# A change to a kernel

A Trainium2 kernel in raw Bass. Each change is traced through the code before it is run; then its result is given, and at the end why.

## The inputs

From the reference program:

~~~python
kernel_name = 'mk_xattn_ffn_d1_seqx_r8_7d802f'
~~~

The reference program's inputs, by name, type and shape:

~~~text
x: float32 [8, 56, 128]
ctx_768: float32 [8, 1500, 96]
L0_xattn_Wq: float32 [128, 512]
L0_xattn_Wk: float32 [96, 512]
L0_xattn_Wv: float32 [96, 512]
L0_xattn_Wout: float32 [512, 128]
L0_xattn_bout: float32 [128]
L0_ffn_clip_x: float32 [1]
L0_ffn_clip_down: float32 [1]
L0_ffn_w_gate: float32 [352, 128]
L0_ffn_w_up: float32 [352, 128]
L0_ffn_w_down: float32 [128, 352]
~~~

## The kernel

This version passes the check below. Parts that the changes do not touch are left out, as marked.

~~~python
import concourse.bass as bass
from concourse import mybir
from contextlib import ExitStack
F32 = mybir.dt.float32
F32R = mybir.dt.float32r
BF16 = mybir.dt.bfloat16
I8 = mybir.dt.int8
ACT = mybir.ActivationFunctionType
ALU = mybir.AluOpType
AX = mybir.AxisListType
B, S, D = 8, 56, 128
M, C = 1500, 96
H, DH = 8, 64
F = 352
KT = 125
T = M // KT
HQ = H * S
G = 4
GQ = HQ // G
MC = 500
NM = M // MC
CHUNKS = G * NM
PAIRS = B // 2
TOK = 2 * S
ALLTOK = B * S
# ... lines 26 to 32 left out
HP = H // 2
RING = 4
SCALE = DH ** -0.5
EPS = 1e-5
QMAX = 127.0
HALVES = [slice(0, ALLTOK // 2), slice(ALLTOK // 2, ALLTOK)]
FT = [(0, 128), (128, 128), (256, 96)]
def chunks_at(b, t):
    if t >= T - 2:
        return [(b + 2, t - (T - 2))] if b + 2 < B else []
    if b + 1 >= B:
        return []
    if b == 0:
        return [(1, c) for c in range(sum(FIRST_CHUNK_PLAN[:t]), sum(FIRST_CHUNK_PLAN[:t + 1]))]
# ... lines 47 to 53 stand in the diff
            return stack.enter_context(nc.sbuf_tensor(name, shape, dt))
        def ps(name, cols=512, dt=F32):
            return stack.enter_context(nc.psum_tensor(name, [128, cols], dt))
        def sem(name):
# ... lines 58 to 64 stand in the diff
        misc = sb("misc", [128, D + 2])
        sig127 = sb("sig127", [128, 2])
        ident_sig = [sb(f"ident_sig{k}", [128, 128]) for k in range(2)]
        x_in = sb("x_in", [TOK, PAIRS, D])
        xb = sb("xb", [TOK, PAIRS, D])
        stats = sb("stats", [TOK, PAIRS, 6])
# ... lines 71 to 73 left out
        nt = sb("nt", [TOK, PAIRS])
        minus_half = sb("minus_half", [TOK, PAIRS])
        xn = sb("xn", [TOK, PAIRS, D])
        xnT = sb("xnT", [D, ALLTOK])
        x1_now = sb("x1_now", [TOK, D])
        x1 = sb("x1", [TOK, PAIRS, D])
# ... lines 80 to 85 stand in the diff
        ctxT_hi = [sb(f"ctxT_hi{p}", [C + 1, M], F32R) for p in range(3)]
        ctxT_lo = [sb(f"ctxT_lo{p}", [C, M], F32R) for p in range(2)]
# ... lines 88 to 90 left out
        chunk_max = sb("chunk_max", [GQ, G, NM])
        maxima = [sb(f"maxima{p}", [GQ, G]) for p in range(2)]
        e_full = sb("e_full", [KT, RING, HQ])
        e_hi = sb("e_hi", [KT, RING, HQ], F32R)
        e_lo = sb("e_lo", [KT, RING, HQ], F32R)
        den_t = sb("den_t", [32, HQ])
# ... lines 97 to 102 stand in the diff
        wd_q = sb("wd_q", [D, F], BF16)
        w8 = sb("w8", [128, 6 * D + F], I8)
# ... lines 105 to 108 left out
        xmax = sb("xmax", [TOK, PAIRS])
# ... lines 110 to 126 left out
        p_m = ps("p_m", NM * 512)
        p_n = ps("p_n", NM * 512)
        p_s = [p_sw[:, 512 * i:512 * i + 512] for i in range(2)]
        p_mb = [p_m[:, 512 * i:512 * i + 512] for i in range(NM)]
        p_nb = [p_n[:, 512 * i:512 * i + 512] for i in range(NM)]
# ... lines 132 to 138 stand in the diff
        u_banks = p_mb
        xh_banks = [p_o[0], p_s[1]]
        y_banks = [p_o[0], p_o[1]]
        names = """
# ... lines 143 to 151 stand in the diff
            h8_made h1_quantised h_quantised y_made y_step out_stored""".split()
        sems = {n: sem(n) for n in names}
        s = type("Sems", (), sems)
        qk_loaded = [sem(f"qk_loaded{k}") for k in range(2)]
        first_ctxT_loaded = [sem(f"first_ctxT_loaded{k}") for k in range(NM)]
# ... lines 157 to 159 left out
        max_moved = [sem(f"max_moved{p}") for p in range(2)]
        block = stack.enter_context(nc.Block())
        def key_piece(k):
            return slice(k * MC, (k + 1) * MC)
# ... lines 164 to 172 left out
        def wait_ctxT_lo(eng, b):
            if b == 0:
                eng.wait_ge(s.first_ctxT_lo_made, NM)
            else:
                eng.wait_ge(s.ctxT_lo_made, NM * b)
# ... lines 178 to 183 left out
        def _(sp):
            def load_ctxT(b):
                sp.dma_start(ctxT_in[b % 2][:, :], ctxT_d[b, :, :]).then_inc(ctxT_loaded[b % 2], 16)
            def load_ctx(b):
                sp.dma_start(ctx_in[b % 2][:, :, :].rearrange("k t c -> k (t c)"), ctx_d[b, :, :])\
                    .then_inc(ctx_loaded[b % 2], 16)
            def move_max(b, g):
                sp.wait_ge(s.max_made, G * (b - 1) + g + 1)
# ... lines 192 to 201 stand in the diff
            load_ctxT(1)
            load_ctx(0)
# ... lines 204 to 214 stand in the diff
            sp.dma_start(wg[:, 0:2, :], wg_d[0:256, :].rearrange("(t p) h -> p t h", p=128)).then_inc(s.ffn_loaded, 16)
            sp.dma_start(wg[0:96, 2, :], wg_d[256:F, :]).then_inc(s.ffn_loaded, 16)
# ... lines 217 to 224 stand in the diff
                if b + 2 < B:
                    sp.wait_ge(s.ctx_lo_made, 3 * (b + 1))
                    load_ctx(b + 2)
                if b + 3 < B:
                    wait_ctxT_lo(sp, b + 1)
                    load_ctxT(b + 3)
            sp.wait_ge(s.y_step, 2)
            sp.dma_start(out_d[:, HALVES[0]], y[:, HALVES[0]]).then_inc(s.out_stored, 16)
            sp.wait_ge(s.out_stored, 32)
        @block.gpsimd
        def _(pool):
            pool.memset(ident[:, :], 0.0).then_inc(s.ident_made, 1)
            pool.wait_ge(s.ident_made, 1)
            pool.memset(minus_half[:, :], -0.5).then_inc(s.consts_made, 1)
            pool.wait_ge(s.consts_made, 1)
            pool.affine_select(out=ident[:, :], in_=ident[:, :], compare_op=ALU.not_equal, fill=1.0,
                               base=0, pattern=[[-1, 128]], channel_multiplier=1).then_inc(s.ident_made, 1)
            pool.wait_ge(s.ident_made, 2)
# ... lines 243 to 246 left out
            pool.tensor_tensor(rstd[:, 0:1], veps[:, 0:1], minus_half[:, 0:1], ALU.pow).then_inc(s.pow_made, 1)
            pool.wait_ge(s.pow_made, 1)
            pool.wait_ge(s.ln_step, 3)
            pool.tensor_tensor(rstd[:, 1:PAIRS], veps[:, 1:PAIRS], minus_half[:, 1:PAIRS], ALU.pow)\
# ... lines 251 to 264 stand in the diff
            pool.wait_ge(ctx_loaded[0], 16)
            pool.tensor_copy(ctx_hi[0][:, :, 0:C], ctx_in[0][:, :, :]).then_inc(s.first_ctx_hi_made, 1)
            pool.wait_ge(s.first_ctx_hi_made, 1)
            def split_q_lo(h):
                pool.wait_ge(s.q_full_made, h + 1)
                pool.tensor_tensor(q_lo[:, 1:B, h * S:(h + 1) * S],
                                   q_full[h].rearrange("p (b i) -> p b i", i=S),
                                   q_hi[0:C, 1:B, h * S:(h + 1) * S], ALU.subtract).then_inc(s.q_lo_made, 1)
                pool.wait_ge(s.q_lo_made, h + 1)
            def split_ctxT_lo(b, k):
# ... lines 275 to 277 left out
                pool.tensor_tensor(ctxT_lo[b % 2][:, key_piece(k)], ctxT_in[b % 2][:, key_piece(k)],
                                   ctxT_hi[b % 3][0:C, key_piece(k)], ALU.subtract).then_inc(s.ctxT_lo_made, 1)
# ... lines 280 to 291 left out
            for n in range(T * B):
# ... lines 293 to 311 left out
                if n == 2 * T + 6:
                    pool.wait_ge(s.misc_loaded, 16)
                    pool.tensor_tensor(xb[:, :, :], x_in[:, :, :],
                                       misc[0:TOK, 0:D].unsqueeze(1).to_broadcast([TOK, PAIRS, D]), ALU.add)\
                        .then_inc(s.xb_made, 1)
                    pool.wait_ge(s.xb_made, 1)
# ... lines 318 to 324 stand in the diff
                        .then_inc(s.pow2_made, 1)
                    pool.wait_ge(s.pow2_made, 4 * p + 1)
                    pool.tensor_tensor(nt2[:, :], rstd2[:, :], rstd2[:, :], ALU.mult).then_inc(s.pow2_made, 1)
                    pool.wait_ge(s.pow2_made, 4 * p + 2)
                    pool.tensor_scalar(nt2[:, :], nt2[:, :], veps2[:, :], 3.0, ALU.mult, ALU.subtract)\
                        .then_inc(s.pow2_made, 1)
# ... lines 331 to 337 stand in the diff
            pool.tensor_tensor(hh[0:96, 2, HALVES[1]], silu[0:96, 2, HALVES[1]], up2[:, HALVES[1]], ALU.mult)\
                .then_inc(s.last_h_made, 1)
        @block.scalar
# ... lines 341 to 348 stand in the diff
                               (p_sw, p_n)[k][:, 0:1024].rearrange("d (k c) -> d k c", k=2)[:, :, 0:2 * C], ACT.Copy)\
                    .then_inc(s.wqk_copied, 1)
# ... lines 351 to 374 stand in the diff
                act.activation(q_hi[0:C, 1:B, h * S:(h + 1) * S], q_psum.rearrange("p (b i) -> p b i", i=S), ACT.Copy)\
                    .then_inc(s.q_hi_made, 1)
                if h < FULL_HEADS:
                    act.activation(q_full[h], q_psum, ACT.Copy).then_inc(s.q_full_made, 1)
            def ctxT1_hi(k):
                if k == 0:
                    wait_ctxT_in(act, 1)
                act.activation(ctxT_hi[1][0:C, key_piece(k)], ctxT_in[1][:, key_piece(k)], ACT.Copy)\
                    .then_inc(s.ctxT1_hi_made, 1)
            for h in range(3):
                split_q(h)
# ... lines 386 to 391 stand in the diff
                    wait_ctxT_in(act, b)
                    if b >= 3:
                        act.wait_ge(s.scored, T * (b - 2))
                act.activation(ctxT_hi[b % 3][0:C, key_piece(k)], ctxT_in[b % 2][:, key_piece(k)], ACT.Copy)\
                    .then_inc(s.ctxT_hi_made, 1)
            def split_ctx_hi(b, k):
# ... lines 398 to 402 left out
                act.activation(ctx_hi[b % 2][:, tiles, 0:C], ctx_in[b % 2][:, tiles, :], ACT.Copy)\
                    .then_inc(s.ctx_hi_made, 1)
            for n in range(T * B):
# ... lines 406 to 420 left out
                else:
# ... lines 422 to 426 left out
                    if n == LO_DVE[0]:
                        act.wait_ge(s.first_max_made, G)
                    else:
                        act.wait_ge(s.lo_dve_made, lo_before(n, LO_DVE))
                    if n == T + 9:
# ... lines 432 to 439 stand in the diff
                    split_ctx_hi(b + 1, t // 3 - 1)
                if t in (4, 7, 10) and b + 2 < B:
                    split_ctxT_hi(b + 2, t // 3 - 1)
            act.wait_ge(s.clip_step, 2)
# ... lines 444 to 449 stand in the diff
                if k < 2:
                    act.activation(dst, src[:, 0:F], ACT.Copy).then_inc(s.wT_copied, 1)
                else:
# ... lines 453 to 458 stand in the diff
            others = HALVES[1]
            act.activation(x8[:, others], xh_banks[1][:, others], ACT.Copy, scale=xs[:, 2:3]).then_inc(s.x8_made, 1)
            act.wait_ge(s.xscale_made, 1)
            for k, cols in enumerate(HALVES):
                act.wait_ge(s.gate_made, k + 1)
                act.activation(silu[:, 0, cols], g0_banks[k][:, cols], ACT.Silu, scale=xscale[:, 0:1])\
# ... lines 465 to 481 left out
        def _(dve):
# ... lines 483 to 501 left out
            dve.tensor_scalar(xn[:, 0, :], x_in[:, 0, :], mv[:, 0, 0:1], rstd[:, 0:1],
                              ALU.subtract, ALU.mult).then_inc(s.xn0_made, 1)
            dve.wait_ge(s.x_loaded, 16)
            for p in range(1, PAIRS):
                last = dve.bn_stats(stats[:, p, :], x_in[:, p, :])
            last.then_inc(s.ln_step, 1)
            dve.wait_ge(s.ln_step, 1)
            for p in range(1, PAIRS):
                last = dve.bn_aggr(mv[:, p, :], stats[:, p, :])
            last.then_inc(s.ln_step, 1)
            dve.wait_ge(s.ln_step, 2)
# ... lines 513 to 532 stand in the diff
                dve.reduce_max(maxima[0][:, g:g + 1], banks[:, :, 0:MC], AX.XY).then_inc(s.first_max_made, 1)
            def split_q_lo(h):
                dve.wait_ge(s.q_hi_made, h + 1)
                heads_q = slice(h * S, (h + 1) * S)
                dve.tensor_tensor(q_lo[:, 1:B, heads_q],
                                  q_banks[h][0:C, S:ALLTOK].rearrange("p (b i) -> p b i", i=S),
                                  q_hi[0:C, 1:B, heads_q], ALU.subtract).then_inc(s.last_q_lo_made, 1)
            def chunk(b, c):
                dve.wait_ge(s.max_scored, CHUNKS * b + c + 1)
                dve.reduce_max(chunk_max[:, c // NM, c % NM:c % NM + 1], p_mb[c % NM][0:GQ, 0:MC], AX.X)\
                    .then_inc(s.chunk_max_made, 1)
# ... lines 544 to 550 stand in the diff
                dve.wait_ge(s.exp_made, 2 * n + 2)
                dve.tensor_tensor(e_lo[:, k, :], p_x[0:KT, 0:HQ], e_hi[:, k, :], ALU.subtract).then_inc(s.lo_dve_made, 1)
            def normalise(b, par, step):
                done = 5 * b
                if step == 0:
                    dve.wait_ge(s.pv_done, T * b + T)
                    dve.transpose(den_t[:, :], p_o[par][C:128, 0:HQ]).then_inc(s.norm_step, 1)
# ... lines 558 to 562 left out
                elif step == 2:
                    dve.wait_ge(s.norm_step, done + 4)
                    dve.transpose(inv[:, :], inv_t[:, :].unsqueeze(2).to_broadcast([C, HQ // 32, 32]))\
# ... lines 566 to 572 stand in the diff
                step = norm_half
                n_blocks = HQ // 64
                halves = [(k, slice(k * (HQ // 2), (k + 1) * (HQ // 2)), slice(k * n_blocks, (k + 1) * n_blocks),
                           slice(k * (H // 2), (k + 1) * (H // 2))) for k in range(2)]
                def columns(k, cols, blocks, heads):
                    dve.transpose(den_t[:, cols], p_o[1][C:128, cols]).then_inc(step[k], 1)
# ... lines 579 to 584 left out
                def rows(k, cols, blocks, heads):
# ... lines 586 to 588 left out
                def scale(first, n_heads):
# ... lines 590 to 653 left out
            for b in range(B):
# ... lines 655 to 657 left out
                for t in range(T):
# ... lines 659 to 670 left out
                    if b == 1 and t == 8:
                        dve.wait_ge(s.clip_exp, 1)
                        dve.tensor_scalar(sig127[:, :], sig127[:, :], 1.0, QMAX, ALU.add, ALU.mult)\
                            .then_inc(s.clip_step, 1)
                    if b == 1 and t == 9:
                        dve.wait_ge(s.clip_step, 1)
# ... lines 677 to 708 stand in the diff
                .then_inc(s.xh_made, 1)
            dve.tensor_copy(x1[:, PAIRS - 1, :], p_x[0:TOK, 0:D]).then_inc(s.x1_kept, 1)
            dve.wait_ge(s.xmax_spread, 1)
            dve.reduce_max(xs[:, 1:2], p_mb[0][:, 0:TOK], AX.X).then_inc(s.xmax_step, 1)
            dve.wait_ge(s.xmax_step, 6)
            dve.reciprocal(xs[:, 2:3], xs[:, 1:2]).then_inc(s.xmax_step, 1)
            own, others = HALVES
            dve.wait_ge(s.xmax_step, 7)
            dve.wait_ge(s.xhT_made, 1)
            dve.tensor_scalar(x8[:, own], xh_banks[0][:, own], xs[:, 2:3], None, ALU.mult).then_inc(s.xmax_step, 1)
            dve.wait_ge(s.xmax_step, 8)
            dve.tensor_copy(xq[:, own], x8[:, own]).then_inc(s.x_quantised, 1)
            dve.tensor_scalar(xscale[:, :], wscale[:, 0:6], xs[:, 1:2], None, ALU.mult).then_inc(s.xscale_made, 1)
# ... lines 722 to 729 left out
            def largest(k, f):
                fn = FT[f][1]
                dve.reduce_max(hh[0:fn, 1, ALLTOK + k:ALLTOK + k + 1], hh[0:fn, f, 0:ALLTOK], AX.X,
                               apply_absolute_value=True).then_inc(s.h_step, 1)
# ... lines 734 to 757 left out
            dve.tensor_tensor(hs[:, 0:1], hs[:, 1:2], wscale[:, 6:7], ALU.mult).then_inc(s.y_step, 1)
            dve.wait_ge(s.y_step, 1)
            for k, cols in enumerate(HALVES):
                dve.wait_ge(s.y_made, k + 1)
                dve.scalar_tensor_tensor(y[:, cols], y_banks[k][:, 0:ALLTOK // 2], hs[:, 0:1], x1T[:, cols],
                                         ALU.mult, ALU.add).then_inc(s.y_step, 1)
        @block.tensor
        def _(pe):
            def busy(n, bank):
                for _ in range(n):
                    pe.matmul(bank[:, :], filler[:, :].to_broadcast([128, 128]),
                              filler[:, :].to_broadcast([128, 512]), start=True, stop=True)
            pe.wait_ge(s.filler_made, 1)
# ... lines 771 to 786 stand in the diff
                if g >= 2:
                    pe.wait_ge(s.first_max_made, g - 1)
                for k in range(NM):
                    if g == 1 and k == 0:
                        pe.wait_ge(s.wqk_copied, 2)
# ... lines 792 to 802 stand in the diff
                g, k = c // NM, c % NM
                if g == 0:
                    wait_ctxT_hi(pe, b, k)
                if b == 1 and k == 0:
                    pe.wait_ge(s.q_hi_made, 2 * g + 2)
                if b == 1 and c < 3:
                    pe.wait_ge(s.last_q_lo_made, c + 2)
# ... lines 810 to 812 left out
                pe.matmul(p_mb[k][0:GQ, 0:MC], q_hi[0:C, b, g * GQ:(g + 1) * GQ],
                          ctxT_hi[b % 3][0:C, key_piece(k)], start=True, stop=True).then_inc(s.max_scored, 1)
            def scores(n):
# ... lines 816 to 829 left out
                if t == 0:
                    pe.wait_ge(max_moved[b % 2], 16 * G * (b // 2 + 1))
                pe.matmul(o, ctxT_hi[b % 3][:, keys], q_hi[:, b, :], start=False, stop=True).then_inc(s.scored, 1)
            def weighted(n):
                b, t = divmod(n, T)
                k, o = n % RING, p_o[b % 2]
                if t == 0:
                    if b == 1:
# ... lines 838 to 844 stand in the diff
                if t % THIRD_T == 0:
                    pe.wait_ge(s.ctx_lo_made, 3 * b + t // THIRD_T + 1)
                pe.wait_ge(s.exp_made, 2 * n + 1)
                pe.matmul(o[:, 0:HQ], ctx_hi[b % 2][:, t, :], e_hi[:, k, :], start=(t == 0), stop=False,
# ... lines 849 to 855 left out
                pe.matmul(o[:, 0:HQ], ctx_hi[b % 2][:, t, :], e_lo[:, k, :], start=False, stop=(t == T - 1),
                          skip_group_check=True).then_inc(s.pv_done, 1)
            def project(p):
                pe.wait_ge(s.attn_made, 2 * p + 2)
                for h in range(H):
# ... lines 861 to 869 stand in the diff
                    last = pe.matmul(p_x[0:TOK, 0:D], attn[:, h, :, :].rearrange("c b i -> c (b i)"), wvo[:, h % 2, h // 2, :],
                                     start=False, stop=(h == H - 1))
                last.then_inc(s.projected, 1)
            def weights_vo():
                pe.wait_ge(s.vo_loaded, 32)
                pe.wait_ge(s.attn_made, 1)
                pe.wait_ge(s.lo_dve_made, lo_before(T + 9, LO_DVE))
                for j in range(HP):
                    for k, bank in enumerate((p_o[0], p_x)):
                        rows = slice(k * DH, (k + 1) * DH)
                        last = pe.matmul(bank[0:C, j * D:(j + 1) * D], wvT[rows, j, :], wout[rows, j, :],
                                         start=True, stop=True)
                last.then_inc(s.wvo_made, 1)
            def transpose_weights(k):
                o = p_mb[k].bitcast(BF16)
                for f, (f0, fn) in enumerate(FT):
                    if k < 2:
                        last = pe.transpose(o[:, f0:f0 + fn], (wg_q, wu_q)[k][0:fn, f, :], ident16[0:fn, 0:fn])
                    else:
                        last = pe.transpose(o[0:fn, f * D:(f + 1) * D], wd_q[:, f0:f0 + fn], ident16[:, :])
# ... lines 890 to 896 stand in the diff
                elif h < 6:
                    pe.wait_ge(s.first_max_made, G - 1)
                else:
# ... lines 900 to 907 stand in the diff
                    pe.wait_ge(s.wqk_copied, g // 2 + 1)
                for k in range(2):
                    last = pe.matmul(first_q[g][:, k * S:(k + 1) * S], wqk[:, k, g, :], xnT[:, 0:S], start=True, stop=True)
# ... lines 911 to 917 stand in the diff
            last.then_inc(s.xnT_made, 1)
            first_max_chunks(2)
            query(0)
            query(1)
# ... lines 922 to 932 stand in the diff
                    pe.wait_ge(s.q_lo_made, FULL_HEADS)
                    pe.wait_ge(s.last_q_lo_made, H - FULL_HEADS)
                    pe.wait_ge(s.minus_copied, 32)
# ... lines 936 to 957 stand in the diff
            pe.wait_ge(s.sig_spread, 2)
# ... lines 959 to 972 stand in the diff
            pe.wait_ge(s.x1T_copied, 1)
# ... lines 974 to 986 left out
            for k in (1, 0):
                last = pe.matmul(u2_banks[k][0:96, HALVES[k]], wuT[:, 256:F], xq[:, HALVES[k]], start=True, stop=True)
# ... lines 989 to 997 left out
            for f, (f0, fn) in enumerate(FT):
# ... lines 999 to 1002 left out
                for k, cols in enumerate(HALVES):
                    last = pe.matmul(y_banks[k][:, 0:ALLTOK // 2], wdT[0:fn, f, :], hq[0:fn, f, cols],
# ... lines 1005 to 1014 left out
def newton_one(dve, r, t, v, step, n):
    dve.scalar_tensor_tensor(t, r, r, v, ALU.mult, ALU.mult).then_inc(step, 1)
    dve.wait_ge(step, n + 1)
    dve.scalar_tensor_tensor(r, t, 3.0, r, ALU.subtract, ALU.mult).then_inc(step, 1)
    dve.wait_ge(step, n + 2)
def kernel(x, ctx_768, L0_xattn_Wq, L0_xattn_Wk, L0_xattn_Wv, L0_xattn_Wout, L0_xattn_bout,
# ... lines 1021 to 1024 left out
    a = {k: np.asarray(v) for k, v in locals().items() if k not in ("np", "bacc", "run_bass_kernel_spmd")}
    ctx = a["ctx_768"]
    arrays = {
# ... lines 1028 to 1035 stand in the diff
                                  np.broadcast_to(a["L0_ffn_clip_x"][None], (128, 1)),
                                  np.broadcast_to(a["L0_ffn_clip_down"][None], (128, 1))], axis=1),
        "wg_d": a["L0_ffn_w_gate"], "wu_d": a["L0_ffn_w_up"], "wd_d": a["L0_ffn_w_down"],
    }
    arrays = {k: np.ascontiguousarray(v) for k, v in arrays.items()}
    nc = bacc.Bacc("TRN2", target_bir_lowering=False, num_devices=1)
    args = [nc.dram_tensor(k, v.shape, mybir.dt.from_np(v.dtype), kind="ExternalInput").ap() for k, v in arrays.items()]
    out = nc.dram_tensor("out_d", (D, ALLTOK), F32, kind="ExternalOutput").ap()
# ... lines 1044 to 1047 left out
~~~

## The check

Each version is built for the chip and then run in the instruction-level simulator with its race detector on. The run must end, and the outputs must be finite and agree with the reference within bounds. A version can fail by a data race, a semaphore race, a deadlock, NaN or inf, wrong values, a read of memory that it has not written, or a refusal by the build. The simulator fills memory that was never written with NaN and refuses most reads of bytes that still belong to an earlier tile.

## Change 1, to the kernel above

~~~diff
--- before.py
+++ after.py
@@ -47,7 +47,7 @@
     return [(b + 1, t + 2)]
 def lo_before(n, tiles):
     return len(tiles) * (n // T) + sum(t < n % T for t in tiles)
-def program(nc, x_d, ctxT_d, ctx_d, wqT_d, wkT_d, wvT_d, wout_d, misc_d, wg_d, wu_d, wd_d, out_d):
+def program(nc, x_d, ctxT_d, ctx_d, wqkT_d, wvT_d, wout_d, misc_d, wg_d, wu_d, wd_d, out_d):
     stack = ExitStack()
     with stack:
         def sb(name, shape, dt=F32):
@@ -58,7 +58,7 @@
             return stack.enter_context(nc.semaphore(name))
         ident = sb("ident", [128, 128])
         ident16 = sb("ident16", [128, 128], BF16)
-        wqT, wkT = sb("wqT", [2 * DH, HP, D]), sb("wkT", [2 * DH, HP, C])
+        wqkT = sb("wqkT", [2 * DH, HP, D + C])
         wvT, wout = sb("wvT", [2 * DH, HP, C]), sb("wout", [2 * DH, HP, D])
         wqk = sb("wqk", [D, 2, HP, C])
         wvo = sb("wvo", [C, 2, HP, D])
@@ -80,6 +80,9 @@
         xh = sb("xh", [TOK, PAIRS, D])
         stats2, mv2 = sb("stats2", [TOK, 6]), sb("mv2", [TOK, 2])
         veps2, rstd2, nt2 = sb("veps2", [TOK, 1]), sb("rstd2", [TOK, 1]), sb("nt2", [TOK, 1])
+        late_stats, late_mv = sb("late_stats", [TOK, 6]), sb("late_mv", [TOK, 2])
+        late_veps, late_rstd, late_nt = sb("late_veps", [TOK, 1]), sb("late_rstd", [TOK, 1]), sb("late_nt", [TOK, 1])
+        late_x, late_max = sb("late_x", [TOK, D]), sb("late_max", [TOK, 1])
         q_hi = sb("q_hi", [C + 1, B, HQ], F32R)
         q_lo = sb("q_lo", [C, B, HQ], F32R)
         ctxT_in = [sb(f"ctxT_in{p}", [C, M]) for p in range(2)]
@@ -97,6 +100,7 @@
         inv_t = sb("inv_t", [C, HQ // 32])
         inv = sb("inv", [C, HQ])
         attn = sb("attn", [C, H, 2, S])
+        attn_late = sb("attn_late", [C, H, 2, S])
         wg, wu = sb("wg", [128, 3, D]), sb("wu", [128, 3, D])
         wd = sb("wd", [D, F])
         wg_q, wu_q = sb("wg_q", [128, 3, D], BF16), sb("wu_q", [128, 3, D], BF16)
@@ -132,7 +136,7 @@
         p_o, p_x = p_nb[0:2], p_nb[2]
         q_banks = [p_s[0], p_s[1], p_s[0], p_s[1], p_mb[0], p_mb[1], p_mb[2], p_o[1]]
         qk_banks = [p_s, p_nb[0:2]]
-        first_q = [p_s[0][0:C, 0:GQ], p_s[1][0:C, 0:GQ], p_x[0:C, 0:GQ], p_x[0:C, GQ:2 * GQ]]
+        first_q = [p_s[0][0:C, 0:GQ]] + [p_x[0:C, g * GQ:(g + 1) * GQ] for g in range(G - 1)]
         g_banks = [p_s[0], p_s[1], p_x]
         g0_banks = [p_s[0], p_o[1]]
         u2_banks = [p_mb[2], p_o[0]]
@@ -143,9 +147,9 @@
             x0_loaded x_loaded vo_loaded misc_loaded ffn_loaded filler_made warm_made ident_made consts_made ones_made minus_made minus_copied
             ln_step ln0_step pow_made xn_made xnT_made xnT_copied wqk_made wqk_copied wvo_made wvo_copied clip_exp clip_step
             first_q_made first_q_hi_made first_q_full_made ctxT0_hi_made ctxT0_rest_made ctxT1_hi_made first_ctxT_lo_made first_ctx_hi_made
-            first_q_lo_made first_chunk_made first_max_made xn0_made shift_made xb_made q_made q_hi_made q_full_made q_lo_made last_q_lo_made row_made ctxT_hi_made ctxT_lo_made ctx_hi_made ctx_lo_made
+            first_q_lo_made first_max_made xn0_made shift_made xb_made q_made q_hi_made q_full_made q_lo_made last_q_lo_made row_made ctxT_hi_made ctxT_lo_made ctx_hi_made ctx_lo_made
             max_scored chunk_max_made max_made scored exp_made lo_made lo_dve_made pv_done norm_step attn_made last_attn_made
-            projected x1_made x1_kept ln2_step veps2_made pow2_made x_centred xh_made
+            projected x1_made x1_kept ln2_step veps2_made pow2_made x_centred xh_made late_projected late_kept late_step late_veps_made late_pow late_xh_made
             w_step w_quantised sig_spread wT_made wT_copied
             xhT_made x1T_made x1T_copied xmax3_step xmax_step xmax_spread xscale_made x8_made x_quantised
             gate_made up_made up2_made silu_made h_made last_h_made h_step hmax_ready hmax_spread hs_made
@@ -192,10 +196,8 @@
                 sp.dma_start(q_hi[C:C + 1, b, g * GQ:(g + 1) * GQ].bitcast(F32),
                              maxima[b % 2][:, g:g + 1]).then_inc(max_moved[b % 2], 16)
             sp.dma_start(x_in[:, 0, :], x_d[:, 0, :]).then_inc(s.x0_loaded, 16)
-            sp.dma_start(wqT[:, 0:2, :], wqT_d[:, 0:2, :]).then_inc(qk_loaded[0], 16)
-            sp.dma_start(wqT[:, 2:HP, :], wqT_d[:, 2:HP, :]).then_inc(qk_loaded[1], 16)
-            sp.dma_start(x_in[:, 1:PAIRS, :], x_d[:, 1:PAIRS, :]).then_inc(s.x_loaded, 16)
-            sp.wait_ge(qk_loaded[0], 32)
+            sp.dma_start(wqkT[:, 2:HP, :], wqkT_d[:, 2:HP, :]).then_inc(qk_loaded[1], 16)
+            sp.wait_ge(s.x0_loaded, 16)
             for k in range(NM):
                 sp.dma_start(ctxT_in[0][:, key_piece(k)], ctxT_d[0, :, key_piece(k)]).then_inc(first_ctxT_loaded[k], 16)
             sp.wait_ge(first_ctxT_loaded[0], 16)
@@ -204,11 +206,13 @@
             sp.wait_ge(s.minus_made, 1)
             for p in range(1, 3):
                 sp.dma_start(ctxT_hi[p][C:C + 1, :].bitcast(F32), ctxT_hi[0][C:C + 1, :].bitcast(F32)).then_inc(s.minus_copied, 16)
-            for g in range(G - 1):
+            for g in range(G - 2):
                 sp.wait_ge(s.first_max_made, g + 1)
                 sp.dma_start(q_hi[C:C + 1, 0, g * GQ:(g + 1) * GQ].bitcast(F32), maxima[0][:, g:g + 1])\
                     .then_inc(max_moved[0], 16)
+            wait_ctxT_lo(sp, 0)
             load_ctx(1)
+            load_ctxT(2)
             sp.dma_start(wvT[:, :, :], wvT_d).then_inc(s.vo_loaded, 16)
             sp.dma_start(wout[:, :, :], wout_d).then_inc(s.vo_loaded, 16)
             sp.dma_start(misc[:, :], misc_d).then_inc(s.misc_loaded, 16)
@@ -217,8 +221,6 @@
             sp.dma_start(wu[:, 0:2, :], wu_d[0:256, :].rearrange("(t p) h -> p t h", p=128)).then_inc(s.ffn_loaded, 16)
             sp.dma_start(wu[0:96, 2, :], wu_d[256:F, :]).then_inc(s.ffn_loaded, 16)
             sp.dma_start(wd[:, :], wd_d).then_inc(s.ffn_loaded, 16)
-            wait_ctxT_lo(sp, 0)
-            load_ctxT(2)
             for b in range(B - 1):
                 for g in range(G):
                     move_max(b + 1, g)
@@ -251,14 +253,12 @@
                 .then_inc(s.pow_made, 1)
             pool.wait_ge(s.pow_made, 2)
             pool.wait_ge(s.shift_made, 1)
-            pool.wait_ge(first_ctxT_loaded[2], 16)
-            pool.tensor_copy(ctxT_hi[0][0:C, key_piece(2)], ctxT_in[0][:, key_piece(2)]).then_inc(s.ctxT0_rest_made, 1)
             pool.wait_ge(s.ctxT0_hi_made, 1)
             pool.wait_ge(s.ctxT0_rest_made, 2)
             for k in range(NM):
                 pool.tensor_tensor(ctxT_lo[0][:, key_piece(k)], ctxT_in[0][:, key_piece(k)], ctxT_hi[0][0:C, key_piece(k)],
                                    ALU.subtract).then_inc(s.first_ctxT_lo_made, 1)
-            pool.wait_ge(s.first_q_full_made, 3)
+            pool.wait_ge(s.first_q_full_made, 2)
             pool.tensor_tensor(q_lo[:, 0, :], e_full[0:C, 0, :], q_hi[0:C, 0, :], ALU.subtract)\
                 .then_inc(s.first_q_lo_made, 1)
             pool.wait_ge(s.first_q_lo_made, 1)
@@ -318,7 +318,7 @@
                 if n == 3 * T + 10:
                     pool.tensor_copy(ident16[:, :], ident[:, :]).then_inc(s.ident_made, 1)
                     pool.wait_ge(s.ident_made, 3)
-                if b % 2 and b >= 3 and t == 2:
+                if b in (3, 5) and t == 2:
                     p = (b - 3) // 2
                     pool.wait_ge(s.veps2_made, p + 1)
                     pool.tensor_tensor(rstd2[:, :], veps2[:, :], minus_half[:, 0:1], ALU.pow)\
@@ -331,7 +331,17 @@
                     pool.wait_ge(s.pow2_made, 4 * p + 3)
                     pool.tensor_tensor(rstd2[:, :], nt2[:, :], rstd2[:, :], ALU.mult).then_inc(s.pow2_made, 1)
                     pool.wait_ge(s.pow2_made, 4 * p + 4)
-            pool.wait_ge(s.veps2_made, PAIRS)
+            pool.wait_ge(s.late_veps_made, 1)
+            pool.tensor_tensor(late_rstd[:, :], late_veps[:, :], minus_half[:, 0:1], ALU.pow).then_inc(s.late_pow, 1)
+            pool.wait_ge(s.late_pow, 1)
+            pool.tensor_tensor(late_nt[:, :], late_rstd[:, :], late_rstd[:, :], ALU.mult).then_inc(s.late_pow, 1)
+            pool.wait_ge(s.late_pow, 2)
+            pool.tensor_scalar(late_nt[:, :], late_nt[:, :], late_veps[:, :], 3.0, ALU.mult, ALU.subtract)\
+                .then_inc(s.late_pow, 1)
+            pool.wait_ge(s.late_pow, 3)
+            pool.tensor_tensor(late_rstd[:, :], late_nt[:, :], late_rstd[:, :], ALU.mult).then_inc(s.late_pow, 1)
+            pool.wait_ge(s.late_pow, 4)
+            pool.wait_ge(s.veps2_made, PAIRS - 1)
             pool.tensor_tensor(rstd2[:, :], veps2[:, :], minus_half[:, 0:1], ALU.pow).then_inc(s.pow2_made, 1)
             pool.wait_ge(s.silu_made, 3)
             pool.wait_ge(s.up2_made, 1)
@@ -341,8 +351,8 @@
         def _(act):
             act.wait_ge(s.warm_made, 1)
             act.activation(warm[:, :], warm[:, :], ACT.Exp)
-            act.dma_start(wkT[:, 0:2, :], wkT_d[:, 0:2, :]).then_inc(qk_loaded[0], 16)
-            act.dma_start(wkT[:, 2:HP, :], wkT_d[:, 2:HP, :]).then_inc(qk_loaded[1], 16)
+            act.dma_start(wqkT[:, 0:2, :], wqkT_d[:, 0:2, :]).then_inc(qk_loaded[0], 16)
+            act.dma_start(x_in[:, 1:PAIRS, :], x_d[:, 1:PAIRS, :]).then_inc(s.x_loaded, 16)
             for k in range(2):
                 act.wait_ge(s.wqk_made, k + 1)
                 act.activation(wqk[:, :, 2 * k:2 * k + 2, :].rearrange("d k j c -> d k (j c)"),
@@ -351,24 +361,21 @@
                 if k == 0:
                     act.wait_ge(s.xnT_made, 1)
                     act.activation(xnT[:, 0:TOK], p_mb[2][:, 0:TOK], ACT.Copy, scale=-0.5).then_inc(s.xnT_copied, 1)
-            for g in range(2):
-                act.wait_ge(s.first_q_made, g + 1)
-                act.activation(q_hi[0:C, 0, g * GQ:(g + 1) * GQ], first_q[g], ACT.Copy).then_inc(s.first_q_hi_made, 1)
+            act.wait_ge(s.first_q_made, 1)
+            act.activation(q_hi[0:C, 0, 0:GQ], first_q[0], ACT.Copy).then_inc(s.first_q_hi_made, 1)
             act.wait_ge(s.first_q_made, G)
-            act.activation(q_hi[0:C, 0, 2 * GQ:HQ], p_x[0:C, 0:2 * GQ], ACT.Copy).then_inc(s.first_q_hi_made, 2)
-            act.activation(e_full[0:C, 0, 2 * GQ:HQ], p_x[0:C, 0:2 * GQ], ACT.Copy).then_inc(s.first_q_full_made, 1)
-            for g in range(2):
-                act.activation(e_full[0:C, 0, g * GQ:(g + 1) * GQ], first_q[g], ACT.Copy)\
-                    .then_inc(s.first_q_full_made, 1)
+            act.activation(q_hi[0:C, 0, GQ:HQ], p_x[0:C, 0:3 * GQ], ACT.Copy).then_inc(s.first_q_hi_made, 3)
+            act.activation(e_full[0:C, 0, GQ:HQ], p_x[0:C, 0:3 * GQ], ACT.Copy).then_inc(s.first_q_full_made, 1)
             act.wait_ge(s.shift_made, 1)
             for p in range(1, PAIRS):
                 act.activation(xn[:, p, :], x_in[:, p, :], ACT.Identity, bias=nt[:, p:p + 1], scale=rstd[:, p:p + 1])\
                     .then_inc(s.xn_made, 1)
+            act.activation(e_full[0:C, 0, 0:GQ], first_q[0], ACT.Copy).then_inc(s.first_q_full_made, 1)
             act.wait_ge(s.xnT_made, 2)
             act.activation(xnT[:, TOK:ALLTOK], p_s[1][:, 0:ALLTOK - TOK], ACT.Copy, scale=-0.5).then_inc(s.xnT_copied, 1)
             def row_copy():
                 act.wait_ge(s.row_made, 1)
-                act.activation(q_hi[C:C + 1, 0, 3 * GQ:HQ], p_o[0][C:C + 1, 3 * GQ:HQ], ACT.Copy).then_inc(max_moved[0], 16)
+                act.activation(q_hi[C:C + 1, 0, 2 * GQ:HQ], p_o[0][C:C + 1, 2 * GQ:HQ], ACT.Copy).then_inc(max_moved[0], 32)
             def split_q(h):
                 q_psum = q_banks[h][0:C, S:ALLTOK]
                 act.wait_ge(s.q_made, h + 1)
@@ -386,6 +393,7 @@
             split_q(3)
             row_copy()
             split_q(4)
+            split_q(5)
             ctxT1_hi(0)
             def split_ctxT_hi(b, k):
                 if k == 0:
@@ -432,8 +440,6 @@
                         act.wait_ge(s.wvo_copied, 2)
                     act.activation(p_x[0:KT, 0:HQ], p_s[n % 2][0:KT, 0:HQ], ACT.Exp, scale=SCALE)\
                         .then_inc(s.exp_made, 1)
-                if n == 0:
-                    split_q(5)
                 if b == 0 and t < 2:
                     ctxT1_hi(t + 1)
                 if t in (3, 6) and b + 1 < B:
@@ -444,6 +450,8 @@
             for k in range(2):
                 act.activation(ident_sig[k][:, :], ident[:, :], ACT.Copy, scale=sig127[:, k:k + 1])\
                     .then_inc(s.sig_spread, 1)
+            act.wait_ge(s.late_projected, 1)
+            act.activation(x1[:, PAIRS - 2, :], p_o[0][0:TOK, 0:D], ACT.Copy).then_inc(s.late_kept, 1)
             for k, dst in enumerate((wgT[:, :], wuT[:, :], wdT[:, :, :])):
                 src = p_mb[k].bitcast(BF16)
                 act.wait_ge(s.wT_made, k + 1)
@@ -453,6 +461,9 @@
                     act.activation(dst[:, 0:2, :], src[:, 0:2 * D].rearrange("p (f n) -> p f n", n=D), ACT.Copy)
                     act.activation(dst[0:96, 2, :], src[0:96, 2 * D:3 * D], ACT.Copy).then_inc(s.wT_copied, 1)
             act.activation(warm[:, :], sig127[0:1, :], ACT.Silu)
+            act.wait_ge(s.late_step, 3)
+            act.wait_ge(s.late_pow, 4)
+            act.activation(xh[:, PAIRS - 2, :], late_x[:, :], ACT.Copy, scale=late_rstd[:, :]).then_inc(s.late_xh_made, 1)
             act.wait_ge(s.x1T_made, 1)
             act.activation(x1T[:, :], p_s[0][:, 0:ALLTOK], ACT.Copy).then_inc(s.x1T_copied, 1)
             act.wait_ge(s.xmax_step, 7)
@@ -513,20 +524,14 @@
             dve.tensor_scalar(veps[:, 1:PAIRS], mv[:, 1:PAIRS, 1], EPS, None, ALU.add).then_inc(s.ln_step, 1)
             dve.wait_ge(first_ctxT_loaded[0], 16)
             dve.tensor_copy(ctxT_hi[0][0:C, key_piece(0)], ctxT_in[0][:, key_piece(0)]).then_inc(s.ctxT0_hi_made, 1)
-            dve.wait_ge(first_ctxT_loaded[1], 16)
-            dve.tensor_copy(ctxT_hi[0][0:C, key_piece(1)], ctxT_in[0][:, key_piece(1)]).then_inc(s.ctxT0_rest_made, 1)
-            def first_chunk(k):
-                dve.wait_ge(s.max_scored, k + 1)
-                dve.reduce_max(chunk_max[:, 0, k:k + 1], p_mb[k][0:GQ, 0:MC], AX.X).then_inc(s.first_chunk_made, 1)
+            for k in range(1, NM):
+                dve.wait_ge(first_ctxT_loaded[k], 16)
+                dve.tensor_copy(ctxT_hi[0][0:C, key_piece(k)], ctxT_in[0][:, key_piece(k)]).then_inc(s.ctxT0_rest_made, 1)
             dve.wait_ge(s.ln_step, 3)
             dve.wait_ge(s.pow_made, 2)
             newton(dve, rstd[:, 1:PAIRS], nt[:, 1:PAIRS], veps[:, 1:PAIRS], s.ln_step, 3)
             dve.scalar_tensor_tensor(nt[:, 1:PAIRS], mv[:, 1:PAIRS, 0], -1.0, rstd[:, 1:PAIRS], ALU.mult, ALU.mult)\
                 .then_inc(s.shift_made, 1)
-            for k in range(NM):
-                first_chunk(k)
-            dve.wait_ge(s.first_chunk_made, NM)
-            dve.reduce_max(maxima[0][:, 0:1], chunk_max[:, 0, :], AX.X).then_inc(s.first_max_made, 1)
             def first_max(g):
                 dve.wait_ge(s.max_scored, NM * (g + 1))
                 banks = (p_m, p_n)[g % 2][0:GQ, :].rearrange("p (k c) -> p k c", k=NM)
@@ -544,7 +549,7 @@
             def group(b, g):
                 dve.wait_ge(s.chunk_max_made, CHUNKS * (b - 1) + NM * g + NM)
                 dve.reduce_max(maxima[b % 2][:, g:g + 1], chunk_max[:, g, :], AX.X).then_inc(s.max_made, 1)
-            for g in range(1, G):
+            for g in range(G):
                 first_max(g)
             def e_lo_from_psum(n):
                 k = n % RING
@@ -566,7 +571,8 @@
                         .then_inc(s.norm_step, 1)
                 else:
                     dve.wait_ge(s.norm_step, done + 5)
-                    dve.tensor_tensor(attn[:, :, par, :], p_o[par][0:C, 0:HQ].rearrange("p (h i) -> p h i", i=S),
+                    pair = attn_late if b in (4, 5) else attn
+                    dve.tensor_tensor(pair[:, :, par, :], p_o[par][0:C, 0:HQ].rearrange("p (h i) -> p h i", i=S),
                                       inv[:, :].rearrange("p (h i) -> p h i", i=S), ALU.mult)\
                         .then_inc(s.attn_made, 1)
             def normalise_last():
@@ -677,32 +683,50 @@
                         dve.reciprocal(sig127[:, :], sig127[:, :]).then_inc(s.clip_step, 1)
                     if 3 <= t <= 6 and b:
                         normalise(b - 1, (b - 1) % 2, t - 3)
-                    if b % 2 == 0 and b and t >= T - 3:
+                    if b in (2, 4) and t >= T - 3:
                         for step in ((0,), (1,), (2, 3))[t - (T - 3)]:
                             residual((b - 2) // 2, step)
-                    if b % 2 and b >= 3 and t == 9:
+                    if b in (3, 5) and t == 9:
                         layernorm2((b - 3) // 2)
                     if b == B - 1 and t % 2:
                         quantise_weights(t // 2)
             e_lo_from_psum(T * B - 1)
-            dve.reduce_max(xmax[:, 0:3], xh[:, 0:3, :], AX.X, apply_absolute_value=True).then_inc(s.xmax3_step, 1)
+            dve.reduce_max(xmax[:, 0:2], xh[:, 0:2, :], AX.X, apply_absolute_value=True).then_inc(s.xmax3_step, 1)
             dve.wait_ge(s.xmax3_step, 1)
-            dve.reduce_max(xmax[:, 2:3], xmax[:, 0:3], AX.X).then_inc(s.xmax_step, 1)
+            dve.reduce_max(xmax[:, 2:3], xmax[:, 0:2], AX.X).then_inc(s.xmax_step, 1)
             normalise_last()
-            dve.wait_ge(s.projected, PAIRS)
+            late = PAIRS - 2
+            dve.wait_ge(s.late_kept, 1)
+            dve.bn_stats(late_stats[:, :], x1[:, late, :]).then_inc(s.late_step, 1)
+            dve.wait_ge(s.late_step, 1)
+            dve.bn_aggr(late_mv[:, :], late_stats[:, :]).then_inc(s.late_step, 1)
+            dve.wait_ge(s.late_step, 2)
+            dve.tensor_scalar(late_veps[:, :], late_mv[:, 1:2], EPS, None, ALU.add).then_inc(s.late_veps_made, 1)
+            dve.tensor_scalar(late_x[:, :], x1[:, late, :], late_mv[:, 0:1], -0.5, ALU.subtract, ALU.mult)\
+                .then_inc(s.late_step, 1)
+            dve.wait_ge(s.late_step, 3)
+            dve.reduce_max(late_max[:, :], late_x[:, :], AX.X, apply_absolute_value=True).then_inc(s.late_step, 1)
+            dve.wait_ge(s.late_step, 4)
+            dve.tensor_scalar(late_max[:, :], late_max[:, :], -1.0, None, ALU.mult).then_inc(s.late_step, 1)
+            dve.wait_ge(s.projected, PAIRS - 1)
             dve.bn_stats(stats2[:, :], p_x[0:TOK, 0:D]).then_inc(s.ln2_step, 1)
-            dve.wait_ge(s.ln2_step, 2 * PAIRS - 1)
+            dve.wait_ge(s.ln2_step, 2 * PAIRS - 3)
             dve.bn_aggr(mv2[:, :], stats2[:, :]).then_inc(s.ln2_step, 1)
-            dve.wait_ge(s.ln2_step, 2 * PAIRS)
+            dve.wait_ge(s.ln2_step, 2 * PAIRS - 2)
             dve.tensor_scalar(veps2[:, :], mv2[:, 1:2], EPS, None, ALU.add).then_inc(s.veps2_made, 1)
             dve.tensor_scalar(x1_now[:, :], p_x[0:TOK, 0:D], mv2[:, 0:1], None, ALU.subtract).then_inc(s.xmax_step, 1)
             dve.wait_ge(s.xmax_step, 2)
             dve.reduce_max(xmax1[:, :], x1_now[:, :], AX.X, apply_absolute_value=True).then_inc(s.xmax_step, 1)
             dve.wait_ge(s.xmax_step, 3)
             dve.tensor_scalar(xmax1[:, :], xmax1[:, :], -0.5, None, ALU.mult).then_inc(s.xmax_step, 1)
-            dve.wait_ge(s.pow2_made, 4 * (PAIRS - 1) + 1)
-            newton_one(dve, rstd2[:, :], nt2[:, :], veps2[:, :], s.ln2_step, 2 * PAIRS)
+            dve.wait_ge(s.late_pow, 4)
+            dve.wait_ge(s.late_step, 5)
+            dve.scalar_tensor_tensor(xmax[:, 2:3], late_max[:, :], late_rstd[:, :], xmax[:, 2:3], ALU.mult, ALU.max)\
+                .then_inc(s.late_step, 1)
+            dve.wait_ge(s.pow2_made, 4 * (PAIRS - 2) + 1)
+            newton_one(dve, rstd2[:, :], nt2[:, :], veps2[:, :], s.ln2_step, 2 * (PAIRS - 1))
             dve.wait_ge(s.xmax_step, 4)
+            dve.wait_ge(s.late_step, 6)
             dve.scalar_tensor_tensor(xmax[:, 3:4], xmax1[:, :], rstd2[:, :], xmax[:, 2:3], ALU.mult, ALU.max)\
                 .then_inc(s.xmax_step, 1)
             dve.tensor_scalar(xh[:, PAIRS - 1, :], x1_now[:, :], rstd2[:, :], -0.5, ALU.mult, ALU.mult)\
@@ -771,16 +795,17 @@
             busy(6, p_x)
             for j in range(HP):
                 if j % 2 == 0:
-                    pe.wait_ge(qk_loaded[j // 2], 32)
+                    pe.wait_ge(qk_loaded[j // 2], 16)
                 for k in range(2):
                     rows = slice(k * DH, (k + 1) * DH)
-                    last = pe.matmul(qk_banks[j // 2][k][:, (j % 2) * C:(j % 2 + 1) * C], wqT[rows, j, :], wkT[rows, j, :],
+                    last = pe.matmul(qk_banks[j // 2][k][:, (j % 2) * C:(j % 2 + 1) * C], wqkT[rows, j, 0:D], wqkT[rows, j, D:D + C],
                                      start=True, stop=True)
                 if j % 2:
                     last.then_inc(s.wqk_made, 1)
-            pe.wait_ge(s.ident_made, 2)
-            pe.wait_ge(s.xn0_made, 1)
-            pe.transpose(p_mb[2][:, 0:TOK], xn[:, 0, :], ident[0:TOK, 0:TOK]).then_inc(s.xnT_made, 1)
+                if j == 2:
+                    pe.wait_ge(s.ident_made, 2)
+                    pe.wait_ge(s.xn0_made, 1)
+                    pe.transpose(p_mb[2][:, 0:TOK], xn[:, 0, :], ident[0:TOK, 0:TOK]).then_inc(s.xnT_made, 1)
             busy(2, p_x)
             def first_max_chunks(g):
                 pe.wait_ge(s.first_q_hi_made, g + 1)
@@ -792,11 +817,7 @@
                     if g == 1 and k == 2:
                         pe.wait_ge(s.first_q_full_made, 1)
                     if g == 0:
-                        if k == 2:
-                            busy(3, p_nb[1])
                         wait_ctxT_hi(pe, 0, k)
-                    if g == 2:
-                        pe.wait_ge(s.first_chunk_made, NM)
                     pe.matmul((p_mb, p_nb)[g % 2][k][0:GQ, 0:MC], q_hi[0:C, 0, g * GQ:(g + 1) * GQ],
                               ctxT_hi[0][0:C, key_piece(k)], start=True, stop=True).then_inc(s.max_scored, 1)
             def max_chunk(b, c):
@@ -838,7 +859,7 @@
                         pe.wait_ge(s.last_q_lo_made, H - FULL_HEADS)
                     elif b >= 2:
                         pe.wait_ge(s.attn_made, b - 1)
-                    if b % 2 and b > 2:
+                    if b in (3, 5):
                         pe.wait_ge(s.x1_made, (b - 1) // 2)
                     if b == 2:
                         pe.wait_ge(s.wvo_copied, 2)
@@ -861,9 +882,16 @@
                     last = pe.matmul(p_o[1][0:TOK, 0:D], attn[:, h, :, :].rearrange("c b i -> c (b i)"), wvo[:, h % 2, h // 2, :],
                                      start=(h == 0), stop=(h == H - 1))
                 last.then_inc(s.projected, 1)
+            def project_late(p):
+                pe.wait_ge(s.attn_made, B - 1)
+                pe.matmul(p_o[0][0:TOK, 0:D], ident[0:TOK, 0:TOK], xb[:, p, :], start=True, stop=False)
+                for h in range(H):
+                    last = pe.matmul(p_o[0][0:TOK, 0:D], attn_late[:, h, :, :].rearrange("c b i -> c (b i)"),
+                                     wvo[:, h % 2, h // 2, :], start=False, stop=(h == H - 1))
+                last.then_inc(s.late_projected, 1)
             def project_last(p):
                 pe.wait_ge(s.lo_dve_made, len(LO_DVE) * B)
-                pe.wait_ge(s.x1_made, p)
+                pe.wait_ge(s.x1_made, PAIRS - 2)
                 pe.matmul(p_x[0:TOK, 0:D], ident[0:TOK, 0:TOK], xb[:, p, :], start=True, stop=False)
                 for h in range(H):
                     pe.wait_ge(s.last_attn_made, min(1 + h // 2, 3))
@@ -890,7 +918,7 @@
                 last.then_inc(s.wT_made, 1)
             def query(h):
                 if h < 2:
-                    pe.wait_ge(s.first_q_full_made, 3)
+                    pe.wait_ge(s.first_q_full_made, 2)
                     pe.wait_ge(s.xnT_copied, 2)
                 elif h < 4:
                     pe.wait_ge(s.q_full_made, h - 1)
@@ -900,8 +928,9 @@
                     pe.wait_ge(s.first_max_made, G)
                 pe.matmul(q_banks[h][0:C, S:ALLTOK], wqk[:, h % 2, h // 2, :], xnT[:, S:ALLTOK], start=True, stop=True)\
                     .then_inc(s.q_made, 1)
-            def row():
-                return pe.matmul(p_o[0][C:C + 1, 3 * GQ:HQ], maxima[0][:, G - 1:G], ident[0:GQ, 0:GQ], start=True, stop=True)
+            def row(g):
+                return pe.matmul(p_o[0][C:C + 1, g * GQ:(g + 1) * GQ], maxima[0][:, g:g + 1], ident[0:GQ, 0:GQ],
+                                 start=True, stop=True)
             pe.wait_ge(s.xnT_copied, 1)
             for g in range(G):
                 if g % 2 == 0:
@@ -911,7 +940,7 @@
                 last.then_inc(s.first_q_made, 1)
             first_max_chunks(0)
             first_max_chunks(1)
-            pe.wait_ge(s.first_q_full_made, 3)
+            busy(3, p_s[1])
             for p in range(1, PAIRS):
                 pe.wait_ge(s.xn_made, p)
                 last = pe.transpose(p_s[1][:, (p - 1) * TOK:p * TOK], xn[:, p, :], ident[0:TOK, 0:TOK])
@@ -922,11 +951,13 @@
             first_max_chunks(3)
             query(2)
             query(3)
+            row(2)
             query(4)
             pe.wait_ge(s.ones_made, 2)
             pe.wait_ge(s.minus_made, 1)
             pe.wait_ge(s.first_max_made, G)
-            row().then_inc(s.row_made, 1)
+            row(3).then_inc(s.row_made, 1)
+            query(5)
             for n in range(T * B):
                 b, t = divmod(n, T)
                 if n == T:
@@ -936,22 +967,24 @@
                 scores(n)
                 for nb, c in chunks_at(b, t):
                     max_chunk(nb, c)
-                if b % 2 == 0 and b and t == 8:
+                if b in (2, 4) and t == 8:
                     project((b - 2) // 2)
-                if b == 0 and t < 3:
-                    query(5 + t)
+                if b == 0 and t < 2:
+                    query(6 + t)
                 if b == 1 and t == 9:
                     weights_vo()
                 if n >= LAG:
                     weighted(n - LAG)
             for n in range(T * B - LAG, T * B):
                 weighted(n)
+            project_late(PAIRS - 2)
             pe.wait_ge(s.w_quantised, 7)
             for k in range(3):
                 transpose_weights(k)
-            pe.wait_ge(s.xh_made, PAIRS - 1)
-            pe.wait_ge(s.x1_kept, PAIRS - 1)
-            for p in range(PAIRS - 1):
+            pe.wait_ge(s.xh_made, PAIRS - 2)
+            pe.wait_ge(s.x1_kept, PAIRS - 2)
+            pe.wait_ge(s.late_kept, 1)
+            for p in range(PAIRS - 2):
                 pe.transpose(xh_banks[p // 2][:, p * TOK:(p + 1) * TOK], xh[:, p, :], ident[0:TOK, 0:TOK])
                 pe.transpose(p_s[0][:, p * TOK:(p + 1) * TOK], x1[:, p, :], ident[0:TOK, 0:TOK])
             pe.wait_ge(s.wT_copied, 3)
@@ -959,14 +992,20 @@
             busy(1, p_mb[1])
             busy(3, p_mb[1])
             project_last(PAIRS - 1)
-            busy(10, p_mb[1])
+            busy(4, p_mb[1])
+            p = PAIRS - 2
+            pe.wait_ge(s.late_kept, 1)
+            pe.transpose(p_s[0][:, p * TOK:(p + 1) * TOK], x1[:, p, :], ident[0:TOK, 0:TOK])
+            pe.wait_ge(s.late_xh_made, 1)
+            pe.transpose(xh_banks[1][:, p * TOK:(p + 1) * TOK], xh[:, p, :], ident[0:TOK, 0:TOK])
+            busy(2, p_mb[1])
             pe.wait_ge(s.xmax_step, 5)
             pe.matmul(p_mb[0][:, 0:TOK], xmax[:, 3:4].to_broadcast([TOK, 128]), ident_sig[0][0:TOK, 0:TOK],
                       start=True, stop=True).then_inc(s.xmax_spread, 1)
-            pe.wait_ge(s.xh_made, PAIRS)
+            pe.wait_ge(s.xh_made, PAIRS - 1)
             pe.transpose(xh_banks[1][:, (PAIRS - 1) * TOK:PAIRS * TOK], xh[:, PAIRS - 1, :], ident[0:TOK, 0:TOK])\
                 .then_inc(s.xhT_made, 1)
-            pe.wait_ge(s.x1_kept, PAIRS)
+            pe.wait_ge(s.x1_kept, PAIRS - 1)
             pe.transpose(p_s[0][:, (PAIRS - 1) * TOK:PAIRS * TOK], x1[:, PAIRS - 1, :], ident[0:TOK, 0:TOK])\
                 .then_inc(s.x1T_made, 1)
             busy(6, p_mb[1])
@@ -1028,8 +1067,9 @@
         "x_in_d": a["x"].reshape(PAIRS, TOK, D).transpose(1, 0, 2),
         "ctxT_d": ctx.transpose(0, 2, 1),
         "ctx_d": ctx.reshape(B, T, KT, C).transpose(0, 2, 1, 3).reshape(B, KT, T * C),
-        "wqT_d": a["L0_xattn_Wq"].reshape(D, HP, 2, DH).transpose(2, 3, 1, 0).reshape(2 * DH, HP, D),
-        "wkT_d": a["L0_xattn_Wk"].reshape(C, HP, 2, DH).transpose(2, 3, 1, 0).reshape(2 * DH, HP, C),
+        "wqkT_d": np.concatenate([a["L0_xattn_Wq"].reshape(D, HP, 2, DH).transpose(2, 3, 1, 0),
+                                  a["L0_xattn_Wk"].reshape(C, HP, 2, DH).transpose(2, 3, 1, 0)],
+                                 axis=3).reshape(2 * DH, HP, D + C),
         "wvT_d": a["L0_xattn_Wv"].reshape(C, HP, 2, DH).transpose(2, 3, 1, 0).reshape(2 * DH, HP, C),
         "wout_d": a["L0_xattn_Wout"].reshape(HP, 2, DH, D).transpose(1, 2, 0, 3).reshape(2 * DH, HP, D),
         "misc_d": np.concatenate([np.broadcast_to(a["L0_xattn_bout"][None], (128, D)),
~~~

### Trace

1. Hunks, in order.
- Signature and buffers: `wqT`/`wkT` become `wqkT`. New buffers are `late_*` and `attn_late`.
- `first_q`: group 0 stays in `p_s[0]`, groups 1 to 3 now lie in `p_x`.
- Semaphores: `first_chunk_made` goes; `late_projected late_kept late_step late_veps_made late_pow late_xh_made` arrive.
- SP: fewer waits before the ctxT pieces, two maxima moved by DMA instead of three, `load_ctxT(2)` earlier.
- GpSimd: the copy of piece 2 goes, `first_q_full_made` 3 becomes 2, and the late Newton chain is added.
- ACT: weight and x loads, merged first-query copies, `row_copy` over `2 * GQ:HQ` with +32, `split_q(5)` before the loop, `late_kept` copy, late `xh`.
- DVE: pieces 1 and 2 of ctxT, `first_max` for all four groups, `attn_late`, late statistics.
- PE: combined weights, transpose at `j == 2`, `row(g)`, `query(5)` earlier, `project_late`, reordered tail transposes.
- Host: `wqkT_d` is concatenated.

2. Weights. Each half is now one DMA, so `pe.wait_ge(qk_loaded[j // 2], 16)` matches one +16. `wqkT[rows, j, 0:D]` is the query part and `D:D + C` the key part. The host concatenates shapes (2, DH, HP, D) and (2, DH, HP, C) on axis 3, giving [128, 4, 224]. Both operands start on the same partition. This closes.

3. First queries. PE writes `p_s[0]` for g=0 after `wqk_copied` 1, and `p_x` columns 0:336 for g=1..3. ACT raises `first_q_hi_made` by 1, then waits `first_q_made` G and adds 3, total 4. `first_max_chunks(g)` waits g+1, so g=1 needs the second copy. Chunk (1,2) overwrites `p_x` after `first_q_full_made` 1, which follows both ACT reads of `p_x`. `query(0)` overwrites `p_s[0]` after `first_q_full_made` 2, raised by the last `e_full` copy. `busy(3, p_s[1])` follows `wqk_copied` 2 on PE. These close.

4. ctxT piece counts. DVE alone now raises `ctxT0_rest_made` twice; GpSimd waits for 2 before the low parts. The lines of `wait_ctxT_hi` are left out, but 2 increments remain. SP's `load_ctxT(2)` follows `wait_ctxT_lo(sp, 0)`, which waits `first_ctxT_lo_made` 3, so `ctxT_in[0]` is free.

5. First maxima, by hand. `first_max(g)` waits `max_scored` 3(g+1) and reads `(p_m, p_n)[g % 2][0:GQ, :]`, with GQ = 448/4 = 112. Thus g=0 reads p_m at 3, g=1 reads p_n at 6, g=2 reads p_m at 9, g=3 reads p_n at 12. PE reuses the banks after `pe.wait_ge(s.first_max_made, g - 1)`: g=2 waits 1, g=3 waits 2. The removed `first_chunk_made` wait is covered by that wait for 1.

6. The row matmuls. After `first_max_chunks(3)` PE runs `query(2)`, `query(3)`, `row(2)`, `query(4)`, then `pe.wait_ge(s.first_max_made, G)` and `row(3)`. Is `row(2)` ordered after the DVE work it touches?
It reads `maxima[0][:, 2:3]`, written by `first_max(2)`, whose increment makes `first_max_made` 3. It writes `p_o[0][C:C + 1, 224:336]`. Since `p_o = p_nb[0:2]`, that is bank 0 of `p_n`, partition 96.

7. The waits before `row(2)`. `first_max_chunks(3)` gave `first_max_made` >= 2. `query(2)` and `query(3)` take the `h < 4` branch and wait only `q_full_made` 1 and 2. The branch with `first_max_made, G - 1` belongs to h=4 and 5, issued after `row(2)`. Could ACT carry the order? `q_full_made` 2 comes from `split_q(1)`, which waits `q_made` 2 from `query(1)`. ACT's earlier DVE wait is `shift_made`, which precedes every `first_max`. `row_copy` waits on `row_made`, later still. Nothing there leads back to `first_max_made` 3 or 4.

8. First conflict: PE's read of `maxima[0][:, 2:3]` against DVE's write in `first_max(2)`. Only 2 is guaranteed, and 3 is needed.
Second conflict: `first_max(3)` reads `p_n` partitions 0..111, columns 0..499 of all three banks. That includes partition 96, columns 224..335 of bank 0, which `row(2)` overwrites. The chunk of group 3 was written there by the PE just before, so DVE must read it afterwards, and PE needs `first_max_made` 4 before overwriting. It holds 2. The Trainium skill's PSUM page says the hardware does not arbitrate two engines on one bank and quadrant, and semaphores must guard it; partition 96 is in quadrant 3 for both. The former `row()` stood behind `pe.wait_ge(s.first_max_made, G)`; only `row(3)` does now.

9. Remaining start-up. SP moves g=0,1 with 16 each, and `row_copy` adds 32, giving 64 as `16 * G` requires. `query(5)` writes `p_mb[1]` after all of `first_max_made`, so that is ordered. ACT's order `split_q(3)`, `row_copy`, `split_q(4)`, `split_q(5)` has no cycle with PE, since `row(3)` waits on DVE only.

10. Late pair. `attn_late` takes b=4,5. `project_late` waits `attn_made` 7, so both halves exist and `normalise(6)` has finished with `p_o[0]`. ACT copies to `x1` and raises `late_kept`; PE waits it before transposing into `p_o[0]`. Then `x1_made` has 2 increments, `project_last` waits 2, and `projected` reaches 3.

11. Late arithmetic. `late_step` reaches 3 with `late_x`, 4 with the maximum, 5 with its negation, 6 with the merge. `late_rstd` ends as r(r²v − 3), near −2/σ, and `late_x` carries −0.5, so `xh` is right; the negated maximum times the negative `late_rstd` is positive. `late_pow` reaches 4, and `pow2_made` 4·2+1 = 9 matches two full Newton passes plus one. No cycle appears: DVE waits `late_kept`, which needs only `attn_made` 7 and earlier ACT work.

12. Weighing. The missing order at `row(2)` is in the dependency graph on every schedule, comes early, and has two independent conflicts. A lucky timing could leave values right, as the maximum only shifts a softmax, but the race detector checks order. The late section closes where its lines are printed. The forecast is a data race between PE's `row(2)` and DVE's `first_max(2)`/`first_max(3)`.

Verdict before the run: it fails with a data race (chance of passing: 6 in 100).

### Result

The version failed with a data race.

~~~text
RaceCondition: Single-core race (core 0)
READ(maxima0) without proper synchronization with prior op WRITE(maxima0) which is DVE instruction #28, but this READ is only synchronized with DVE instructions through #27.
Prior Instruction I-1153 : DVE TensorReduce wait:S[max_scored]>=9 out=[dt.float32@maxima0_set+2:[[4, 112], [1, 1]]] in=[dt.float32@p_m_set:[[1536, 112], [512, 3], [1, 500]]] op=AluOpType.max axis=AxisListType.XY  update:S[first_max_made]++1
Current Instruction I-1801 :  PE Matmult out=[dt.float32@p_n_set+147680:[[1536, 1], [1, 112]]] in=[dt.float32@ident_set:[[128, 112], [1, 112]], dt.float32@maxima0_set+2:[[4, 112], [1, 1]]] start_tensor_calc=True stop_tensor_calc=True tile_size=(128, 32) tile_position=(0, 96) 
~~~

## Trying a fix

Steps 6 to 8 already found this fault. The message's READ is `row(2)` (I-1801) of `maxima0_set+2`; its WRITE is `first_max(2)` (I-1153, DVE #28, `max_scored` >= 9). PE is synchronized only through #27. `row(2)` belongs behind `pe.wait_ge(s.first_max_made, G)`, which also covers step 8's bank conflict.

~~~diff
--- before.py
+++ after.py
@@ -952,9 +952,9 @@
             query(2)
             query(3)
-            row(2)
             query(4)
             pe.wait_ge(s.ones_made, 2)
             pe.wait_ge(s.minus_made, 1)
             pe.wait_ge(s.first_max_made, G)
+            row(2)
             row(3).then_inc(s.row_made, 1)
             query(5)
~~~

Behind the wait for 4, both DVE operations in question have finished: `first_max(2)` has written the column and `first_max(3)` has read `p_n`. The two row matmuls write disjoint columns, and `row_made` on the later one covers both, so `row_copy` stays ordered. No count or buffer changes, and DVE needs neither row to reach 4, so no cycle arises. The main risk is a later fault in the late pair or in left-out lines. Chance of passing: 85 in 100.

The patched version passed the check.

The run confirms that the order now suffices in the simulator, though the patched version was not run on a chip. The patch cures the fault: the output of `row(2)` needs the wait for `G`; its input needs only `first_max_made` 3, which that wait covers. The patch adds no wait. It gives up issuing `row(2)` ahead of `query(4)`. Moving that wait above `row(2)` would also serve, but would hold `query(4)` back with it. The message names the `maxima` read alone; no run tested the bank conflict separately.

## Why change 1 failed

The deciding rule, that engines run in parallel and need a semaphore between them, is in the Trainium skill's architecture overview. Before the change the single `row()` stood behind the wait for `G`, so both its input and its output bank were covered. A chip could meet the fault as a maximum not yet written, an overwritten score or a PSUM collision in that bank and quadrant. Timing may hide it; not run.

The trace in hindsight. Steps 7 and 8 decided it. The message names the first conflict of step 8; the second, against `first_max(3)`, it does not name, but the printed offset, 147680 = 96·1536 + 224, confirms its address, and in the patched version the same wait covers it.

Step 9, "`row(3)` waits on DVE only", is false: `ones_made` 2 and `minus_made` 1 precede it, with increments not printed, and `query(3)` ahead of it needs ACT's `q_full_made` 2. Step 11, "needs only `attn_made` 7 and earlier ACT work", is false: `project_late` follows every `weighted`, which also waits `ctx_lo_made`.

Step 1, "fewer waits before the ctxT pieces", is false: SP still has one wait there, `x0_loaded` 16 in place of `qk_loaded[0]` 32. It does not touch the fault.

Steps 4 and 10 partly rest on left-out lines (`wait_ctxT_hi`, the `x1_made` increments). The patched version's pass leaves no fault found there.

To carry over. When an instruction is placed above a semaphore wait, compare the count its queue already holds with the count needed for each operand, including the last reader of what it overwrites (in PSUM, of its bank and quadrant). Adding a wait for the input alone can leave the output unordered.
